# A change to a kernel

A Trainium2 kernel in Tile for eight cores. Each change is traced through the code before it is run; then its result is given, and at the end why.

## The inputs

From the reference program:

~~~python
kernel_name = 'mk_adaln_d1_jaxref_r8_420d3e'
~~~

The reference program's inputs, by name, type and shape, before any split over the cores:

~~~text
L0_attn_hidden_states: bfloat16 [8, 1024, 128]
L0_attn_Wq: bfloat16 [128, 128]
L0_attn_Wk: bfloat16 [128, 128]
L0_attn_Wv: bfloat16 [128, 128]
L0_attn_Wg: bfloat16 [128, 128]
L0_attn_Wo: bfloat16 [128, 128]
L0_attn_lepe_w: bfloat16 [128, 1, 5]
L0_attn_lepe_b: bfloat16 [128]
L0_ffn_Wg: bfloat16 [128, 8]
L0_ffn_bg: bfloat16 [8]
L0_ffn_W1: bfloat16 [8, 128, 256]
L0_ffn_b1: bfloat16 [8, 256]
L0_ffn_W2: bfloat16 [8, 256, 128]
L0_ffn_b2: bfloat16 [8, 128]
L0_c: bfloat16 [8, 128]
L0_wmod: bfloat16 [128, 768]
~~~

## The kernel

This version passes the check below.

~~~python
import numpy as np
import concourse.bass as bass
from concourse import mybir
from concourse.libnrt import PhysicalAddress, get_dma_mask_from_physical, logical_to_physical_core_id
AF = mybir.ActivationFunctionType
AL = mybir.AluOpType
BF = mybir.dt.bfloat16
H = mybir.dt.float16
F32 = mybir.dt.float32
AX = mybir.AxisListType
S, D, NT, NE, HD = 1024, 128, 8, 8, 256
OS = 1.0 / 64
GROUPS = [(0, 4), (4, 6), (6, 8)]
def input_shard_spec():
    b = ("core_a", "core_b", "hbm")
    return {"L0_attn_hidden_states": (b, None, None), "L0_c": (b, None)}
def _tables():
    inv = 1.0 / 10000.0 ** (np.arange(0, 16, 2, dtype=np.float32) / 16)
    pos = np.arange(S, dtype=np.float32)
    ang = pos[:, None] * inv[None, :]
    cos = np.concatenate([np.cos(ang), np.cos(ang)], 1)
    sin = np.concatenate([np.sin(ang), -np.sin(ang)], 1)
    ck = cos.reshape(128, NT * 16)
    sk = sin.reshape(128, NT * 16)
    blk = np.kron(np.eye(8), np.ones((16, 16))) / 64
    hm8 = np.kron(np.eye(8), np.ones((16, 1)))
    perm = np.zeros((128, 128))
    for h in range(8):
        for i in range(8):
            perm[h * 16 + i + 8, h * 16 + i] = -1.0
            perm[h * 16 + i, h * 16 + i + 8] = 1.0
    const = np.concatenate([np.eye(128), ck, sk, blk, hm8, perm], 1).astype(np.float16)
    sin = np.abs(1.0) * np.concatenate([np.sin(ang), np.sin(ang)], 1)
    cq = np.tile(cos.reshape(128, NT, 16).transpose(2, 1, 0).reshape(16, S), (8, 1))
    sq = np.tile(sin.reshape(128, NT, 16).transpose(2, 1, 0).reshape(16, S), (8, 1))
    qtab = (0.25 * np.concatenate([cq, sq], 1)).astype(np.float16)
    return const, qtab
def _swap(ap):
    return ap.rearrange("p j (h t i) -> p j h t i", t=2, i=8)[:, :, :, ::-1, :]
def _body(nc, tc, ins, out, sb, hp, psy, T, bank, mine, const_d, qtab_d):
    P = "L0_attn_"
    Q = "L0_ffn_"
    x = T([128, NT, 128], BF, "x")
    xs = ins[P + "hidden_states"][0].rearrange("(p j) d -> p j d", p=128)
    cst = T([128, 648], H, "cst")
    qtab = T([128, 2, S], H, "qtab")
    ccol = T([128, 1], BF, "ccol")
    wmod = T([128, 768], BF, "wmod")
    wts = {n: T([128, 128], BF, n) for n in ("Wk", "Wv", "Wq", "Wg", "Wo")}
    lw = T([128, 5], BF, "lw")
    lb = T([128, 1], BF, "lb")
    wgate = T([128, NE], BF, "wgate")
    bg = T([128, NE], BF, "bg")
    b1r = T([16, 128], BF, "b1r")
    b2r = T([8, 128], BF, "b2r")
    w1 = T([128, NE, HD], BF, "w1")
    w2r = T([128, 16, 128], BF, "w2r")
    w2 = T([128, 16, 128], H, "w2")
    junk = T([1, 2], F32, "junk")
    ones = T([128, 128], H, "ones")
    wz = T([128, 128], BF, "wz")
    nhalf = T([128, NT], F32, "nhalf")
    hT = T([128, NT, 130], H, "hT")
    vb = T([128, NT, 129], H, "vb")
    vsx = T([128, 136], H, "vsx")
    nc.vector.memset(wz[:], 0.0)
    nc.vector.memset(junk[:], 0.0)
    wtile = [psy.tile([128, 512], F32, name="ps_warm", tag="y")]
    def warm(n, cols=512, ps=None):
        for _ in range(n):
            nc.tensor.matmul((ps or wtile[0])[:, 0:cols], wz[:], wz[:, 0:1].to_broadcast([128, cols]), start=True, stop=True)
    warm(8)
    with nc.allow_non_contiguous_dma(reason="small columns"):
        nc.sync.dma_start(out=x[:], in_=xs)
        nc.scalar.dma_start(out=ccol[:], in_=ins["L0_c"][0:1, :].rearrange("o k -> k o"))
        nc.scalar.dma_start(out=cst[:], in_=const_d[:])
        nc.scalar.activation(junk[:, 1:2], junk[:, 0:1], AF.Gelu)
        nc.sync.dma_start(out=wmod[:], in_=ins["L0_wmod"][:, :])
        for n in ("Wk", "Wv", "Wq", "Wg", "Wo"):
            nc.sync.dma_start(out=wts[n][:], in_=ins[P + n][:, :])
        nc.gpsimd.dma_start(out=lw[:], in_=ins[P + "lepe_w"][:, 0, :])
        nc.gpsimd.dma_start(out=lb[:], in_=ins[P + "lepe_b"][:].rearrange("(k o) -> k o", o=1))
        nc.gpsimd.dma_start(out=b1r[:], in_=ins[Q + "b1"][:, :].rearrange("e (t h) -> (e t) h", t=2))
        nc.gpsimd.dma_start(out=b2r[:], in_=ins[Q + "b2"][:, :])
        nc.sync.dma_start(out=qtab[:], in_=qtab_d[:].rearrange("p (t s) -> p t s", t=2))
        nc.sync.dma_start(out=wgate[:], in_=ins[Q + "Wg"][:, :])
        nc.sync.dma_start(out=bg[:], in_=ins[Q + "bg"][:].unsqueeze(0).to_broadcast([128, NE]))
        nc.sync.dma_start(out=w1[:], in_=ins[Q + "W1"][:, :, :].rearrange("e d h -> d e h"))
        nc.sync.dma_start(out=w2r[:], in_=ins[Q + "W2"][:, :, :].rearrange("e (t h) d -> h (e t) d", t=2))
    nc.vector.memset(ones[:], 1.0 / 128)
    nc.vector.memset(nhalf[:], -0.5)
    nc.vector.memset(hT[:, :, 0:1], 0.0)
    nc.vector.memset(hT[:, :, 129:130], 0.0)
    nc.vector.memset(vb[:, :, 128:129], 1.0)
    nc.vector.memset(vsx[:, 128:136], float(S))
    ident = cst[:, 0:128]
    ck = cst[:, 128:256].rearrange("p (j i) -> p j i", j=NT)
    sk = cst[:, 256:384].rearrange("p (j i) -> p j i", j=NT)
    blk = cst[:, 384:512]
    hm8 = cst[:, 512:520]
    perm = cst[:, 520:648]
    chalf = T([128, 1], F32, "chalf")
    th = T([128, 1], F32, "th")
    sil = T([128, 1], F32, "sil")
    shl = T([128, 2], BF, "shl")
    nc.scalar.mul(chalf[:], ccol[:], 0.5)
    nc.scalar.activation(th[:], ccol[:], AF.Tanh, scale=0.5)
    nc.scalar.activation(sil[:], th[:], AF.Identity, scale=chalf[:], bias=chalf[:])
    nc.scalar.activation(shl[:, 0:1], th[:], AF.Identity, scale=chalf[:], bias=chalf[:])
    nc.scalar.activation(shl[:, 1:2], shl[:, 0:1], AF.Identity, scale=-1.0, bias=sil[:])
    st = T([128, NT, 6], F32, "st")
    mv = T([128, NT, 2], F32, "mv")
    ve = T([128, NT], F32, "ve")
    rs = T([128, NT], F32, "rs")
    xn = T([128, NT, 128], H, "xn")
    def bn(*js):
        for j in js:
            nc.vector.bn_stats(st[:, j, :], x[:, j, :])
    def ag(*js):
        for j in js:
            nc.vector.bn_aggr(mv[:, j, :], st[:, j, :])
    def ep(j):
        sl = slice(j, j + 2)
        nc.vector.tensor_scalar(ve[:, sl], mv[:, sl, 1], 1e-5, None, op0=AL.add)
        nc.gpsimd.tensor_tensor(rs[:, sl], ve[:, sl], nhalf[:, sl], op=AL.pow)
    bn(0, 1, 2)
    ag(0, 1)
    bn(3)
    ep(0)
    bn(4)
    ag(2, 3)
    bn(5)
    ep(2)
    bn(6)
    ag(4, 5)
    bn(7)
    ep(4)
    wkvT = T([128, 256], H, "wkvT")
    wqgT = T([128, 384], H, "wqgT")
    wvl = T([128, 640], H, "wvl")
    woT = T([128, 128], H, "woT")
    modc = T([128, 6], F32, "modc")
    gbb = T([128, 129], F32, "gbb")
    ps_mod = bank("ps_mod")
    for i in range(6):
        for t in range(2):
            nc.tensor.matmul(ps_mod[:, i:i + 1], wmod[:, i * 128:(i + 1) * 128], shl[:, t:t + 1], start=(t == 0), stop=(t == 1))
    for t in range(2):
        nc.tensor.matmul(ps_mod[:, 128:256], shl[:, t:t + 1].to_broadcast([128, 128]), wmod[:, 640:768], start=(t == 0), stop=(t == 1))
    ps_w = bank("ps_w")
    nc.tensor.matmul(ps_w[:, 0:128], wts["Wk"][:], ident, start=True, stop=True)
    nc.tensor.matmul(ps_w[:, 128:256], wts["Wv"][:], ident, start=True, stop=True)
    ps_wq = bank("ps_wq")
    nc.tensor.matmul(ps_wq[:, 0:128], wts["Wq"][:], ident, start=True, stop=True)
    nc.tensor.matmul(ps_wq[:, 256:384], wts["Wq"][:], perm, start=True, stop=True)
    nc.tensor.matmul(ps_wq[:, 128:256], wts["Wg"][:], ident, start=True, stop=True)
    b1c = T([128, 16], F32, "b1c")
    ps_b = bank("ps_b")
    nc.tensor.matmul(ps_b[:, 0:16], b1r[:], ident[0:16, 0:16], start=True, stop=True)
    nc.scalar.copy(modc[:], ps_mod[:, 0:6])
    ca1 = T([128, 1], F32, "ca1")
    cb1 = T([128, 1], F32, "cb1")
    nc.scalar.add(ca1[:], modc[:, 1:2], 1.0)
    nc.scalar.copy(wkvT[:], ps_w[:, 0:256])
    nc.scalar.copy(gbb[:, 0:128], ps_mod[:, 128:256])
    nc.scalar.copy(gbb[:, 128:129], ps_mod[:, 2:3])
    nc.scalar.add(cb1[:], modc[:, 4:5], 1.0)
    sa, sbc = modc[:, 0:1], modc[:, 3:4]
    def as4(ps):
        return ps[:].rearrange("p (j t) -> p j t", j=4)
    ps_t, ps_k, ps_vv = {}, {}, {}
    def xnm(*js):
        for j in js:
            nc.vector.tensor_scalar(xn[:, j, :], x[:, j, :], mv[:, j, 0:1], rs[:, j:j + 1], op0=AL.subtract, op1=AL.mult)
    hs = T([128, 4], F32, "hs")
    hsh = T([128, 3], H, "hsh")
    def ln_t(k, j0, j1):
        ps = bank("ps_t")
        for i in range(j0, j1):
            nc.tensor.matmul(ps[:, (i - j0) * 128:(i - j0 + 1) * 128], xn[:, i, :], ident, start=True, stop=True)
        nc.scalar.activation(hT[:, j0:j1, 1:129], ps[:, 0:(j1 - j0) * 128].rearrange("p (j t) -> p j t", t=128),
                             AF.Identity, bias=sa, scale=ca1[:], accum_out=hs[:, k:k + 1])
    kb = T([128, NT, 128], H, "kb")
    kc = T([128, NT, 128], H, "kc")
    ks = T([128, NT, 128], H, "ks")
    def kv_mm(hf):
        ps_k[hf] = bank("ps_k")
        ps_vv[hf] = bank("ps_vv")
        for i in range(4):
            nc.tensor.matmul(ps_k[hf][:, i * 128:(i + 1) * 128], hT[:, hf * 4 + i, 1:129], wkvT[:, 0:128], start=True, stop=True)
        for i in range(4):
            nc.tensor.matmul(ps_vv[hf][:, i * 128:(i + 1) * 128], hT[:, hf * 4 + i, 1:129], wkvT[:, 128:256], start=True, stop=True)
    def k_rope(hf, direct=False):
        sl = slice(hf * 4, hf * 4 + 4)
        src = as4(ps_k[hf]) if direct else kb[:, sl, :]
        nc.vector.tensor_tensor(kc[:, sl, :].rearrange("p j (h i) -> p j h i", i=16), src.rearrange("p j (h i) -> p j h i", i=16),
                                ck[:, sl, :].unsqueeze(2).to_broadcast([128, 4, 8, 16]), op=AL.mult)
        for t in range(2):
            kih = src.rearrange("p j (h t i) -> p j h t i", t=2, i=8)[:, :, :, t, :]
            ksh = ks[:, sl, :].rearrange("p j (h t i) -> p j h t i", t=2, i=8)[:, :, :, 1 - t, :]
            nc.vector.tensor_tensor(ksh, kih, sk[:, sl, t * 8:t * 8 + 8].unsqueeze(2).to_broadcast([128, 4, 8, 8]), op=AL.mult)
    qb = T([128, 2, S], H, "qb")
    qcs = T([128, 2, S], H, "qcs")
    gT = T([128, S], H, "gT")
    ps_q = {}
    def q_mm(hf, t, direct=False):
        ps_q[hf, t] = bank("ps_q")
        w = wqgT[:, 0:128] if t == 0 else wqgT[:, 256:384]
        cs = slice(hf * 512, hf * 512 + 512)
        nc.tensor.matmul(ps_q[hf, t][:], w, hT[:, hf * 4:hf * 4 + 4, 1:129], start=True, stop=True)
        if direct:
            nc.vector.tensor_tensor(qcs[:, t, cs], ps_q[hf, t][:], qtab[:, t, cs], op=AL.mult)
        else:
            nc.scalar.copy(qb[:, t, cs], ps_q[hf, t][:])
    def q_rope(hf, t, eng):
        cs = slice(hf * 512, hf * 512 + 512)
        eng.tensor_tensor(qcs[:, t, cs], qb[:, t, cs], qtab[:, t, cs], op=AL.mult)
    nc.scalar.copy(wqgT[:], ps_wq[:, 0:384])
    nc.scalar.copy(b1c[:], ps_b[:, 0:16])
    lwf = T([128, 5], F32, "lwf")
    lbf = T([128, 1], F32, "lbf")
    nc.scalar.mul(lwf[:], lw[:], OS)
    nc.scalar.mul(lbf[:], lb[:], OS)
    warm(2)
    xnm(0, 1)
    ag(6, 7)
    xnm(2)
    ep(6)
    xnm(3)
    ln_t(0, 0, 4)
    xnm(4, 5)
    ln_t(1, 4, 6)
    warm(2)
    xnm(6, 7)
    ln_t(2, 6, 8)
    kv_mm(0)
    k_rope(0, True)
    kv_mm(1)
    nc.scalar.copy(vb[:, 0:4, 0:128], as4(ps_vv[0]))
    nc.scalar.copy(kb[:, 4:8, :], as4(ps_k[1]))
    nc.scalar.copy(vb[:, 4:8, 0:128], as4(ps_vv[1]))
    nc.vector.tensor_copy(hsh[:], hs[:, 0:3])
    k_rope(1)
    q_mm(0, 0, True)
    gab = T([128, 129], F32, "gab")
    gsg = T([128, 129], F32, "gsg")
    gcl = T([128, 129], F32, "gcl")
    gbv = T([128, 128], H, "gbv")
    dga = T([128, 128], H, "dga")
    dlw = T([128, 5, 128], H, "dlw")
    b2s = T([8, 128], H, "b2s")
    g = nc.gpsimd
    for t in (2, 1, 3, 0, 4):
        g.tensor_scalar(dlw[:, t, :], ident, lwf[:, t:t + 1], None, op0=AL.mult)
    g.tensor_scalar(gab[:], gbb[:], 0.25, None, op0=AL.max)
    g.tensor_scalar(gcl[:], gbb[:], -0.25, None, op0=AL.min)
    g.tensor_scalar(gsg[:], gbb[:], 0.0, None, op0=AL.is_ge)
    g.tensor_tensor(gab[:], gab[:], gcl[:], op=AL.subtract)
    g.tensor_tensor(gab[:], gab[:], gsg[:], op=AL.mult)
    g.tensor_tensor(gcl[:], gcl[:], gab[:], op=AL.add)
    g.tensor_scalar(dga[:], ident, gcl[:, 128:129], 1.0 / OS, op0=AL.mult, op1=AL.mult)
    g.tensor_scalar(gbv[:], gcl[:, 0:128], 1.0, None, op0=AL.mult)
    ps_s = bank("ps_s")
    ps_v = bank("ps_v")
    def kv_sum(*js):
        for j in js:
            nc.tensor.matmul(ps_s[:, 0:129], kc[:, j, :], vb[:, j, :], start=(j == 0), stop=False)
            nc.tensor.matmul(ps_s[:, 0:129], ks[:, j, :], vb[:, j, :], start=False, stop=(j == 7))
    ps_g = {0: psy.tile([128, 512], F32, name="ps_g", tag="y")}
    ps_wl = bank("ps_wl")
    ps_wo = psy.tile([128, 512], F32, name="ps_wo", tag="y")
    nc.tensor.matmul(ps_g[0][:], wqgT[:, 128:256], hT[:, 0:4, 1:129], start=True, stop=True)
    kv_sum(0, 1, 2, 3)
    nc.tensor.matmul(ps_wl[:], wts["Wv"][:], dlw[:, 0:4, :], start=True, stop=True)
    nc.tensor.matmul(ps_wo[:, 0:128], wts["Wv"][:], dlw[:, 4, :], start=True, stop=True)
    nc.scalar.copy(wvl[:, 0:512], ps_wl[:])
    nc.scalar.copy(wvl[:, 512:640], ps_wo[:, 0:128])
    q_mm(0, 1)
    kv_sum(4, 5, 6, 7)
    for k in range(3):
        nc.tensor.matmul(ps_v[:, 0:128], hsh[:, k:k + 1].to_broadcast([128, 128]), wkvT[:, 128:256], start=(k == 0), stop=(k == 2))
    kvx = T([128, 136], H, "kvx")
    nc.scalar.mul(vsx[:, 0:128], ps_v[:, 0:128], 1.0 / 64)
    nc.vector.tensor_tensor(kvx[:, 0:128], ps_s[:, 0:128], blk, op=AL.mult)
    nc.vector.tensor_tensor(kvx[:, 128:136], hm8, ps_s[:, 128:129].to_broadcast([128, 8]), op=AL.mult)
    q_rope(0, 1, nc.vector)
    nc.scalar.copy(gT[:, 0:512], ps_g[0][:])
    def gate_mm(hf):
        ps_g[hf] = bank("ps_g")
        nc.tensor.matmul(ps_g[hf][:], wqgT[:, 128:256], hT[:, hf * 4:hf * 4 + 4, 1:129], start=True, stop=True)
        nc.scalar.copy(gT[:, hf * 512:hf * 512 + 512], ps_g[hf][:])
    x2 = T([128, NT, 128], F32, "x2")
    h2T = T([128, S], H, "h2T")
    xn2 = T([128, NT, 128], H, "xn2")
    st2 = T([128, NT, 6], F32, "st2")
    mv2 = T([128, NT, 2], F32, "mv2")
    ve2 = T([128, NT], F32, "ve2")
    rs2 = T([128, NT], F32, "rs2")
    rden = T([128, NT, 8], F32, "rden")
    ot = T([128, NT, 128], H, "ot")
    oT = T([128, S], H, "oT")
    top = T([128, NT, 8], F32, "top")
    msk = T([128, NT, 8], F32, "msk")
    z = T([128, NT, 8], F32, "z")
    en = T([128, NT, 2, 8], F32, "en")
    ez = T([128, NT, 8], F32, "ez")
    ed = T([128, NT, 8], F32, "ed")
    lgs = {}
    sm = T([128, NT, 2], F32, "sm")
    gts = T([128, NT, 8], H, "gts")
    gTr = T([8, S], H, "gTr")
    gB = T([128, NE, S], H, "gB")
    v = nc.vector
    ps_l, ps_n, ps_o, ps_t2 = {}, {}, {}, {}
    def rng(hf):
        return slice(hf * 4, hf * 4 + 4), slice(hf * 512, hf * 512 + 512), [(i, hf * 4 + i) for i in range(4)]
    def lepe(hf, part=None):
        if part in (None, 0):
            ps_l[hf] = psy.tile([128, 512], F32, name="ps_l", tag="y")
        segs = []
        for dl in (0, -1, 1, -2, 2):
            j = hf * 4
            while j < hf * 4 + 4:
                carry = (j + dl) // 8
                e = j
                while e < hf * 4 + 4 and (e + dl) // 8 == carry:
                    e += 1
                segs.append((dl, j, e, carry))
                j = e
        for n, (dl, j, e, carry) in enumerate(segs):
            if part is not None and part != (abs(dl) > 1):
                continue
            j0 = j + dl - 8 * carry
            i0, i1 = j - hf * 4, e - hf * 4
            nc.tensor.matmul(ps_l[hf][:, i0 * 128:i1 * 128], wvl[:, (dl + 2) * 128:(dl + 3) * 128],
                             hT[:, j0:j0 + e - j, 1 + carry:129 + carry], start=(n == 0), stop=False)
    def num(hf):
        for a in range(2):
            ps_n[hf, a] = bank("ps_n")
            po2 = ps_n[hf, a][:].rearrange("p (i e) -> p i e", i=2)[:, :, 0:136]
            nc.tensor.matmul(po2, ones[:], vsx[:].unsqueeze(1).to_broadcast([128, 2, 136]), start=True, stop=False)
            for i in range(2):
                j = hf * 4 + a * 2 + i
                po = ps_n[hf, a][:, i * 256:i * 256 + 136]
                nc.tensor.matmul(po, qcs[:, 0, j * 128:(j + 1) * 128], kvx[:], start=False, stop=False)
                nc.tensor.matmul(po, qcs[:, 1, j * 128:(j + 1) * 128], kvx[:], start=False, stop=(i == 1))
    def n4(hf, a):
        return ps_n[hf, a][:].rearrange("p (j e) -> p j e", j=2), slice(hf * 4 + a * 2, hf * 4 + a * 2 + 2)
    def recip(hf):
        for a in range(2):
            ps, s2 = n4(hf, a)
            v.reciprocal(rden[:, s2, :], ps[:, :, 128:136])
    def otm(hf, parts=(0, 1)):
        for a in parts:
            ps, s2 = n4(hf, a)
            v.tensor_tensor(ot[:, s2, :].rearrange("p j (h i) -> p j h i", i=16),
                            ps[:, :, 0:128].rearrange("p j (h i) -> p j h i", i=16),
                            rden[:, s2, :].unsqueeze(3).to_broadcast([128, 2, 8, 16]), op=AL.mult)
    def ott(hf):
        for ii in range(4):
            nc.tensor.matmul(ps_l[hf][:, ii * 128:(ii + 1) * 128], ot[:, hf * 4 + ii, :], ident, start=False, stop=(ii == 3))
    def oTm(hf):
        sl, cs, js = rng(hf)
        v.scalar_tensor_tensor(oT[:, cs], ps_l[hf][:], lbf[:], gT[:, cs], op0=AL.add, op1=AL.mult)
    def wo(hf):
        sl, cs, js = rng(hf)
        ps_o[hf] = bank("ps_o")
        nc.tensor.matmul(ps_o[hf][:], ident, x[:, sl, :], start=True, stop=False)
        for i, j in js:
            nc.tensor.matmul(ps_o[hf][:, i * 128:(i + 1) * 128], oT[:, j * 128:(j + 1) * 128], woT[:], start=False, stop=(i == 3))
    def bn2(hf):
        sl, cs, js = rng(hf)
        for js2 in ((js[0:2], js[2:4]) if hf == 0 else (js,)):
            s2 = slice(js2[0][1], js2[-1][1] + 1)
            for i, j in js2:
                yield v.bn_stats(st2[:, j, :], x2[:, j, :] if hf else ps_o[hf][:, i * 128:(i + 1) * 128])
            if js2[-1][0] == 3 and hf == 0:
                nc.scalar.copy(x2[:, sl, :], ps_o[hf][:].rearrange("p (j d) -> p j d", j=4))
            for i, j in js2:
                yield v.bn_aggr(mv2[:, j, :], st2[:, j, :])
            yield v.tensor_scalar(ve2[:, s2], mv2[:, s2, 1], 1e-5, None, op0=AL.add)
            nc.gpsimd.tensor_tensor(rs2[:, s2], ve2[:, s2], nhalf[:, s2], op=AL.pow)
    def norm2(hf, i0=0, i1=4):
        for i in range(i0, i1):
            j = hf * 4 + i
            (g if j == 7 else v).tensor_scalar(xn2[:, j, :], x2[:, j, :], mv2[:, j, 0:1], rs2[:, j:j + 1], op0=AL.subtract, op1=AL.mult)
    def norm2t(hf, i0=0, i1=4, act=False):
        pa = bank("ps_t2")
        for i in range(i0, i1):
            nc.tensor.matmul(pa[:, i * 128:(i + 1) * 128], xn2[:, hf * 4 + i, :], ident, start=True, stop=True)
        o = h2T[:, hf * 512 + i0 * 128:hf * 512 + i1 * 128]
        if act:
            nc.scalar.activation(o, pa[:, i0 * 128:i1 * 128], AF.Identity, bias=sbc, scale=cb1[:])
        else:
            v.tensor_scalar(o, pa[:, i0 * 128:i1 * 128], cb1[:], sbc, op0=AL.mult, op1=AL.add)
    def logits(hf):
        sl, cs, js = rng(hf)
        ps_lg = bank("ps_lg")
        nc.tensor.matmul(ps_lg[:, 0:32].rearrange("p (j h) -> p j h", h=8), ident, bg[:].unsqueeze(1).to_broadcast([128, 4, 8]), start=True, stop=False)
        for i, j in js:
            nc.tensor.matmul(ps_lg[:, i * 8:i * 8 + 8], h2T[:, j * 128:(j + 1) * 128], wgate[:], start=False, stop=(i == 3))
        lgs[hf] = ps_lg[:, 0:32].rearrange("p (j h) -> p j h", h=8)
    def route(hf):
        sl, cs, js = rng(hf)
        lg = lgs[hf]
        for i, j in js:
            yield v.max(top[:, j, :], lg[:, i, :])
        yield v.tensor_tensor(z[:, sl, :], lg, top[:, sl, 0:1].to_broadcast([128, 4, 8]), op=AL.subtract)
        yield v.tensor_tensor(msk[:, sl, :], lg, top[:, sl, 1:2].to_broadcast([128, 4, 8]), op=AL.is_ge)
    def tanh(hf):
        sl = slice(hf * 4, hf * 4 + 4)
        nc.scalar.activation(ez[:, sl, :], z[:, sl, :], AF.Tanh, scale=0.1)
    def route2(hf):
        sl, cs, js = rng(hf)
        yield v.tensor_scalar(ed[:, sl, :], ez[:, sl, :], -1.0, 1.0, op0=AL.mult, op1=AL.add)
        yield v.reciprocal(ed[:, sl, :], ed[:, sl, :])
        yield v.scalar_tensor_tensor(en[:, sl, 0, :], ez[:, sl, :], 1.0, ed[:, sl, :], op0=AL.add, op1=AL.mult)
        yield v.tensor_tensor(en[:, sl, 1, :], en[:, sl, 0, :], msk[:, sl, :], op=AL.mult)
        yield v.tensor_reduce(sm[:, sl, :], en[:, sl, :, :], axis=AX.X, op=AL.add)
        yield v.scalar_tensor_tensor(sm[:, sl, 0], sm[:, sl, 0], 1e-9, sm[:, sl, 1], op0=AL.mult, op1=AL.add)
        yield v.reciprocal(sm[:, sl, 0], sm[:, sl, 0])
        yield v.tensor_tensor(gts[:, sl, :], en[:, sl, 1, :], sm[:, sl, 0:1].to_broadcast([128, 4, 8]), op=AL.mult)
    def run(*gens):
        gens = list(gens)
        while gens:
            for gen in list(gens):
                if next(gen, None) is None:
                    gens.remove(gen)
    def route3(hf):
        sl, cs, js = rng(hf)
        ps_gt = bank("ps_gt")
        for i, j in js:
            nc.tensor.matmul(ps_gt[0:8, i * 128:(i + 1) * 128], gts[:, j, :], ident, start=True, stop=True)
        v.tensor_copy(gTr[:, cs], ps_gt[0:8, :])
        for e in range(NE):
            nc.sync.dma_start(out=gB[:, e, cs], in_=gTr[e:e + 1, cs].unsqueeze(1).to_broadcast([1, 128, 512]))
    hh, hgs, ps_y = {}, {}, {}
    phs = {}
    def up(hf, u):
        sl, cs, js = rng(hf)
        e, t = u // 2, u % 2
        phs[hf, u] = bank("ps_h")
        nc.tensor.matmul(phs[hf, u][:], w1[:, e, t * 128:(t + 1) * 128], h2T[:, cs], start=True, stop=True)
    def gelu(hf, u):
        hh[hf, u] = hp.tile([128, 512], H, name="hh", tag="hh", bufs=24)
        nc.scalar.activation(hh[hf, u][:], phs[hf, u][:], AF.Gelu, bias=b1c[:, u:u + 1])
    def hgm(hf, u):
        cs = slice(hf * 512, hf * 512 + 512)
        e = u // 2
        hgs[hf, u] = hp.tile([128, 512], H, name="hg", tag="hg", bufs=10)
        eng = g if u % 4 == 1 and (hf == 0 or u < 8) else v
        eng.tensor_tensor(hgs[hf, u][:], hh[hf, u][:], gB[:, e, cs], op=AL.mult)
    def down(hf, u, first, last):
        sl, cs, js = rng(hf)
        if first:
            ps_y[hf] = psy.tile([128, 512], F32, name="ps_y", tag="y")
            for i, j in js:
                nc.tensor.matmul(ps_y[hf][:, i * 128:(i + 1) * 128], gTr[:, j * 128:(j + 1) * 128], b2s[:], start=(i == 0), stop=False)
        for i, j in js:
            nc.tensor.matmul(ps_y[hf][:, i * 128:(i + 1) * 128], hgs[hf, u][:, i * 128:(i + 1) * 128], w2[:, u, :], start=False, stop=(last and i == 3))
    def fin(t0, t1):
        hf = t0 // 4
        cs = slice(t0 * 128, t1 * 128)
        ys = slice((t0 - hf * 4) * 128, (t1 - hf * 4) * 128)
        v.tensor_tensor(mine[:, cs].rearrange("p (j d) -> p j d", d=128),
                        ps_y[hf][:, ys].rearrange("p (j d) -> p j d", d=128), x2[:, t0:t1, :], op=AL.add)
    def own(hf):
        cs = slice(hf * 512, hf * 512 + 512)
        eng = nc.scalar if hf else nc.sync
        eng.dma_start(out=out[0].rearrange("(p j) d -> p (j d)", p=128)[:, cs], in_=mine[:, cs])
    def scale_w2(ts):
        for t in ts:
            g.tensor_tensor(w2[:, t * 2:t * 2 + 2, :], w2r[:, t * 2:t * 2 + 2, :],
                            gbv[:].unsqueeze(1).to_broadcast([128, 2, 128]), op=AL.mult)
    scale_w2(range(0, 1))
    g.tensor_tensor(b2s[:], b2r[:], gbv[0:8, :], op=AL.mult)
    lepe(0, 0)
    num(0)
    q_mm(1, 0)
    q_mm(1, 1)
    lepe(0, 1)
    recip(0)
    otm(0)
    ott(0)
    ps_wo2 = bank("ps_wo2")
    nc.tensor.matmul(ps_wo2[:, 0:128], wts["Wo"][:], dga[:], start=True, stop=True)
    nc.scalar.copy(woT[:], ps_wo2[:, 0:128])
    q_rope(1, 0, v)
    oTm(0)
    wo(0)
    q_rope(1, 1, v)
    num(1)
    gate_mm(1)
    lepe(1)
    run(bn2(0))
    scale_w2(range(1, 8))
    recip(1)
    otm(1)
    wt2 = bank("ps_warm2")
    warm(2, 512, wt2)
    ott(1)
    norm2(0, 0, 2)
    norm2t(0, 0, 2, True)
    norm2(0, 2, 4)
    norm2t(0, 2, 4)
    warm(1, 512, wt2)
    oTm(1)
    up(0, 0)
    logits(0)
    wo(1)
    up(0, 1)
    wtile[0] = psy.tile([128, 512], F32, name="ps_warm", tag="y")
    cast = [
        (0.1, lambda: (run(route(0)), tanh(0), nc.scalar.copy(x2[:, 4:8, :], ps_o[1][:].rearrange("p (j d) -> p j d", j=4)))),
        (0.75, lambda: run(route2(0), bn2(1))),
        (3.4, lambda: route3(0)),
        (4.1, lambda: norm2(1)),
        (5.0, lambda: norm2t(1)),
        (5.9, lambda: (logits(1), run(route(1)))),
        (7.35, lambda: tanh(1)),
    ]
    rt = route2(1)
    def chain(n):
        for _ in range(n):
            next(rt)
    dv, pool = 7.0, 7.0
    for hf in range(2):
        done = []
        for u in range(16):
            ready = 0.58 * (hf * 16 + u + 1) + 0.3
            ready = max(ready, (7.0 if hf == 0 else 12.9) + 0.55 * (u // 2))
            if u % 4 == 1 and (hf == 0 or u < 8):
                t = max(pool, ready)
                pool = e = t + 1.15
            else:
                if hf == 0 and u in (2, 3, 4):
                    dv = max(dv, 7.8)
                    cast.append((dv, lambda n={2: 3, 3: 3, 4: 2}[u]: chain(n)))
                    dv += 0.5
                if hf == 0 and u == 6:
                    cast.append((dv - 0.2, lambda: route3(1)))
                    dv += 0.7
                if hf == 1 and u == 7:
                    cast.append((dv, lambda: (fin(0, 4), own(0))))
                    dv += 0.6
                t = max(dv, ready)
                dv = e = t + 0.335
            cast.append((t, lambda hf=hf, u=u: hgm(hf, u)))
            done.append((e + 0.1, u))
        done.sort()
        for t, u in done:
            cast.append((t, lambda hf=hf, u=u, f=(u == done[0][1]), l=(u == done[-1][1]): down(hf, u, f, l)))
    end = max(c[0] for c in cast)
    for k in range(32):
        if k > 1:
            cast.append((0.571 * (k - 4) + 0.05, lambda k=k: (up(k // 16, k % 16), warm(1, 256) if k < 12 else None)))
        cast.append((0.571 * k, lambda k=k: gelu(k // 16, k % 16)))
    for _, f in sorted(cast, key=lambda c: c[0]):
        f()
    fin(4, 6)
    fin(6, 8)
    own(1)
def kernel(tc, ins, outs):
    nc = tc.nc
    out = outs[0]
    P = "L0_attn_"
    Q = "L0_ffn_"
    const_np, qtab_np = _tables()
    const_d = nc.inline_tensor(const_np, name="const_tab")
    qtab_d = nc.inline_tensor(qtab_np, name="q_tab")
    with (
        tc.sbuf_pool(name="sb", bufs=1) as sb,
        tc.sbuf_pool(name="hp", bufs=4) as hp,
        tc.psum_pool(name="psy", bufs=2) as psy,
        tc.psum_pool(name="psb", bufs=6) as psb,
    ):
        def T(shape, dt, name):
            return sb.tile(shape, dt, name=name)
        def bank(name):
            return psb.tile([128, 512], F32, name=name, tag="b")
        every = T([128, 8, S], BF, "every")
        mine = T([128, S], BF, "mine")
        with tc.manual_schedule():
            _body(nc, tc, ins, out, sb, hp, psy, T, bank, mine, const_d, qtab_d)
        with tc.collective(replica_groups=[list(range(8))], shared_outs=[every[:]], sems=len(GROUPS)) as cc:
            for arm in tc.SwitchCoreId([mybir.EngineType.Pool, mybir.EngineType.SP], n=128):
                rank = arm.logical % 8
                root = arm.logical - rank
                dst = logical_to_physical_core_id(root, arm.node_id_4, trn_type="TRN2")
                if rank != 0:
                    pa = PhysicalAddress.from_phys(dst, node_id=arm.node_id_4)
                    mask = get_dma_mask_from_physical(arm.pa.phys, dst)
                    for g, (t0, t1) in enumerate(GROUPS):
                        cc.remote_dma(every[:, rank, t0 * 128:t1 * 128], mine[:, t0 * 128:t1 * 128],
                                      remote_sem=cc.sems[g], pid=pa.pnc, routing_id=pa.rid, dma_engine_mask=mask)
                else:
                    cc.wait_entry_barrier(synchronizes=[every[:]])
                    n = 0
                    for r in range(1, 8):
                        s = logical_to_physical_core_id(root + r, arm.node_id_4, trn_type="TRN2")
                        n += bin(get_dma_mask_from_physical(s, dst)).count("1")
                    for g, (t0, t1) in enumerate(GROUPS):
                        cc.wait_inc(cc.sems[g], n, acquire=[every[:, :, t0 * 128:t1 * 128]])
                        nc.sync.dma_start(out=out[1:8].rearrange("r (p j) d -> p r (j d)", p=128)[:, :, t0 * 128:t1 * 128],
                                          in_=every[:, 1:8, t0 * 128:t1 * 128])
~~~

## The check

Each version is built for the chip and then run in the instruction-level simulator with its race detector on. The run must end, and the outputs must be finite and agree with the reference within bounds. A version can fail by a data race, a semaphore race, a deadlock, NaN or inf, wrong values, a read of memory that it has not written, or a refusal by the build. The simulator fills memory that was never written with NaN and refuses most reads of bytes that still belong to an earlier tile. Tile gives a tile its slot at its first write; tiles of one tag take their slots in the order in which the code first writes them, while other ready work may be reordered; a deadlock over slots is found when the kernel is built.

## Change 1, to the kernel above

~~~diff
--- before.py
+++ after.py
@@ -308,6 +308,7 @@
     lgs = {}
     sm = T([128, NT, 2], F32, "sm")
     gts = T([128, NT, 8], H, "gts")
+    gtf = T([128, NT, 8], F32, "gtf")
     gTr = T([8, S], H, "gTr")
     gB = T([128, NE, S], H, "gB")
     v = nc.vector
@@ -384,15 +385,21 @@
         for i in range(i0, i1):
             j = hf * 4 + i
             (g if j == 7 else v).tensor_scalar(xn2[:, j, :], x2[:, j, :], mv2[:, j, 0:1], rs2[:, j:j + 1], op0=AL.subtract, op1=AL.mult)
-    def norm2t(hf, i0=0, i1=4, act=False):
-        pa = bank("ps_t2")
+    pas = {}
+    def norm2t_mm(hf, i0=0, i1=4):
+        pas[hf] = bank("ps_t2")
         for i in range(i0, i1):
-            nc.tensor.matmul(pa[:, i * 128:(i + 1) * 128], xn2[:, hf * 4 + i, :], ident, start=True, stop=True)
+            nc.tensor.matmul(pas[hf][:, i * 128:(i + 1) * 128], xn2[:, hf * 4 + i, :], ident, start=True, stop=True)
+    def norm2t_cp(hf, i0=0, i1=4, act=False):
+        pa = pas[hf]
         o = h2T[:, hf * 512 + i0 * 128:hf * 512 + i1 * 128]
         if act:
             nc.scalar.activation(o, pa[:, i0 * 128:i1 * 128], AF.Identity, bias=sbc, scale=cb1[:])
         else:
             v.tensor_scalar(o, pa[:, i0 * 128:i1 * 128], cb1[:], sbc, op0=AL.mult, op1=AL.add)
+    def norm2t(hf, i0=0, i1=4, act=False):
+        norm2t_mm(hf, i0, i1)
+        norm2t_cp(hf, i0, i1, act)
     def logits(hf):
         sl, cs, js = rng(hf)
         ps_lg = bank("ps_lg")
@@ -419,6 +426,7 @@
         yield v.tensor_reduce(sm[:, sl, :], en[:, sl, :, :], axis=AX.X, op=AL.add)
         yield v.scalar_tensor_tensor(sm[:, sl, 0], sm[:, sl, 0], 1e-9, sm[:, sl, 1], op0=AL.mult, op1=AL.add)
         yield v.reciprocal(sm[:, sl, 0], sm[:, sl, 0])
+        yield v.tensor_tensor(gtf[:, sl, :], en[:, sl, 1, :], sm[:, sl, 0:1].to_broadcast([128, 4, 8]), op=AL.mult)
         yield v.tensor_tensor(gts[:, sl, :], en[:, sl, 1, :], sm[:, sl, 0:1].to_broadcast([128, 4, 8]), op=AL.mult)
     def run(*gens):
         gens = list(gens)
@@ -426,14 +434,16 @@
             for gen in list(gens):
                 if next(gen, None) is None:
                     gens.remove(gen)
-    def route3(hf):
-        sl, cs, js = rng(hf)
-        ps_gt = bank("ps_gt")
-        for i, j in js:
-            nc.tensor.matmul(ps_gt[0:8, i * 128:(i + 1) * 128], gts[:, j, :], ident, start=True, stop=True)
-        v.tensor_copy(gTr[:, cs], ps_gt[0:8, :])
-        for e in range(NE):
+    def gT_mm(hf):
+        ps_gt[hf] = bank("ps_gt")
+        for i, j in rng(hf)[2]:
+            nc.tensor.matmul(ps_gt[hf][0:8, i * 128:(i + 1) * 128], gts[:, j, :], ident, start=True, stop=True)
+    def gT_cp(hf, e0):
+        sl, cs, js = rng(hf)
+        v.tensor_copy(gTr[:, cs], ps_gt[hf][0:8, :])
+        for e in range(e0, NE):
             nc.sync.dma_start(out=gB[:, e, cs], in_=gTr[e:e + 1, cs].unsqueeze(1).to_broadcast([1, 128, 512]))
+    ps_gt, ps_e = {}, {}
     hh, hgs, ps_y = {}, {}, {}
     phs = {}
     def up(hf, u):
@@ -444,20 +454,27 @@
     def gelu(hf, u):
         hh[hf, u] = hp.tile([128, 512], H, name="hh", tag="hh", bufs=24)
         nc.scalar.activation(hh[hf, u][:], phs[hf, u][:], AF.Gelu, bias=b1c[:, u:u + 1])
-    def hgm(hf, u):
+    def hgm(hf, u, eng):
         cs = slice(hf * 512, hf * 512 + 512)
-        e = u // 2
         hgs[hf, u] = hp.tile([128, 512], H, name="hg", tag="hg", bufs=10)
-        eng = g if u % 4 == 1 and (hf == 0 or u < 8) else v
-        eng.tensor_tensor(hgs[hf, u][:], hh[hf, u][:], gB[:, e, cs], op=AL.mult)
-    def down(hf, u, first, last):
-        sl, cs, js = rng(hf)
-        if first:
-            ps_y[hf] = psy.tile([128, 512], F32, name="ps_y", tag="y")
-            for i, j in js:
-                nc.tensor.matmul(ps_y[hf][:, i * 128:(i + 1) * 128], gTr[:, j * 128:(j + 1) * 128], b2s[:], start=(i == 0), stop=False)
-        for i, j in js:
+        eng.tensor_tensor(hgs[hf, u][:], hh[hf, u][:], gB[:, u // 2, cs], op=AL.mult)
+    def y_init(hf):
+        ps_y[hf] = psy.tile([128, 512], F32, name="ps_y", tag="y")
+        for i, j in rng(hf)[2]:
+            nc.tensor.matmul(ps_y[hf][:, i * 128:(i + 1) * 128], gTr[:, j * 128:(j + 1) * 128], b2s[:], start=(i == 0), stop=False)
+    def down(hf, u, last):
+        for i in range(4):
             nc.tensor.matmul(ps_y[hf][:, i * 128:(i + 1) * 128], hgs[hf, u][:, i * 128:(i + 1) * 128], w2[:, u, :], start=False, stop=(last and i == 3))
+    def edown(hf, u, own_bank):
+        e, t = u // 2, u % 2
+        if t == 0:
+            ps_e[hf, e] = psy.tile([128, 512], F32, name="ps_e", tag="y") if own_bank else bank("ps_e")
+        for i in range(4):
+            nc.tensor.matmul(ps_e[hf, e][:, i * 128:(i + 1) * 128], hh[hf, u][:, i * 128:(i + 1) * 128], w2[:, u, :],
+                             start=(t == 0 and i == 0), stop=(t == 1 and i == 3))
+    def eacc(hf, e, i):
+        j = hf * 4 + i
+        v.scalar_tensor_tensor(x2[:, j, :], ps_e[hf, e][:, i * 128:(i + 1) * 128], gtf[:, j, e:e + 1], x2[:, j, :], op0=AL.mult, op1=AL.add)
     def fin(t0, t1):
         hf = t0 // 4
         cs = slice(t0 * 128, t1 * 128)
@@ -509,54 +526,87 @@
     logits(0)
     wo(1)
     up(0, 1)
-    wtile[0] = psy.tile([128, 512], F32, name="ps_warm", tag="y")
-    cast = [
-        (0.1, lambda: (run(route(0)), tanh(0), nc.scalar.copy(x2[:, 4:8, :], ps_o[1][:].rearrange("p (j d) -> p j d", j=4)))),
-        (0.75, lambda: run(route2(0), bn2(1))),
-        (3.4, lambda: route3(0)),
-        (4.1, lambda: norm2(1)),
-        (5.0, lambda: norm2t(1)),
-        (5.9, lambda: (logits(1), run(route(1)))),
-        (7.35, lambda: tanh(1)),
-    ]
-    rt = route2(1)
-    def chain(n):
-        for _ in range(n):
-            next(rt)
-    dv, pool = 7.0, 7.0
+    tasks, HOP = {}, 0.12
+    def add(name, eng, cost, deps, prio, fn=None, alloc=None, lag=HOP):
+        tasks[name] = [eng, cost, deps, prio, fn, alloc, lag]
+    def seq(gen, name, costs, first, prio, n=None):
+        dep = first
+        for i, c in enumerate(costs):
+            add(f"{name}{i}", "v", c, dep, prio, lambda: next(gen))
+            dep = [f"{name}{i}"]
+    K = {0: 4, 1: 3}
+    POOL = {0: (9, 13), 1: (7, 9, 11, 13)}
+    add("g_start", "g", 1.6, [], 0)
+    add("wo1", "x", 0.05, [], 0)
+    seq(route(0), "ra", (0.08, 0.08, 0.08, 0.08, 0.1, 0.1), [], 0)
+    add("th0", "a", 0.12, ["ra4"], -1, lambda: tanh(0))
+    add("x2c", "a", 0.48, ["wo1"], 0.5, lambda: nc.scalar.copy(x2[:, 4:8, :], ps_o[1][:].rearrange("p (j d) -> p j d", j=4)))
+    seq(route2(0), "rb", (0.09, 0.27, 0.1, 0.1, 0.14, 0.08, 0.09, 0.1, 0.1), ["th0"], 0)
+    seq(bn2(1), "bn", (0.2,) * 4 + (0.075,) * 4 + (0.07,), ["x2c"], 1)
+    add("pow1", "g", 1.0, ["bn8"], 0)
+    for i in range(4):
+        add(f"xn{i}", "g" if i == 3 else "v", 0.76 if i == 3 else 0.256, ["pow1"], 2, lambda i=i: norm2(1, i, i + 1))
+    add("h2", "p", 0.27, [f"xn{i}" for i in range(4)], -2, lambda: norm2t_mm(1), alloc="h2c")
+    add("h2c", "v", 0.72, ["h2"], 1, lambda: norm2t_cp(1))
+    add("lg", "p", 0.15, ["h2c"], -2, lambda: logits(1), alloc="rc5")
+    seq(route(1), "rc", (0.08, 0.08, 0.08, 0.08, 0.1, 0.1), ["lg"], 1)
+    add("th1", "a", 0.12, ["rc4"], -1, lambda: tanh(1))
+    seq(route2(1), "rd", (0.09, 0.27, 0.1, 0.1, 0.14, 0.08, 0.09, 0.1, 0.1), ["th1"], 1)
     for hf in range(2):
-        done = []
+        gat = ("rb8", "rd8")[hf]
+        add(f"gt{hf}", "p", 0.27, [gat], -1, lambda hf=hf: gT_mm(hf), alloc=f"gc{hf}")
+        add(f"gc{hf}", "v", 0.6, [f"gt{hf}"], 1, lambda hf=hf: gT_cp(hf, K[hf]))
+        add(f"yi{hf}", "p", 0.27, [f"gc{hf}"] + ([f"ea0,1,{i}" for i in range(4)] if hf == 0 else []), 50, lambda hf=hf: y_init(hf))
+        downs = []
         for u in range(16):
-            ready = 0.58 * (hf * 16 + u + 1) + 0.3
-            ready = max(ready, (7.0 if hf == 0 else 12.9) + 0.55 * (u // 2))
-            if u % 4 == 1 and (hf == 0 or u < 8):
-                t = max(pool, ready)
-                pool = e = t + 1.15
+            k, e = hf * 16 + u, u // 2
+            if k > 1:
+                add(f"up{k}", "p", 0.263, (["h2c"] if hf else []) + [f"ge{k - 5}"] * (k > 6), k - 3, lambda hf=hf, u=u: up(hf, u), alloc=f"ge{k}")
+            add(f"ge{k}", "a", 0.571, [f"up{k}"] if k > 1 else [], k, lambda hf=hf, u=u: gelu(hf, u))
+            if e < K[hf]:
+                own_bank = (hf == 0 and e < 2)
+                add(f"ed{k}", "p", 0.265, [f"ge{k}"] + ([f"ed{k - 1}"] if u % 2 else []), k + 1,
+                    lambda hf=hf, u=u, o=own_bank: edown(hf, u, o), alloc=None if own_bank or u % 2 else f"ea{hf},{e},3")
+                if u % 2:
+                    for i in range(4):
+                        add(f"ea{hf},{e},{i}", "v", 0.2, [f"ed{k}", gat], 3 + k, lambda hf=hf, e=e, i=i: eacc(hf, e, i))
             else:
-                if hf == 0 and u in (2, 3, 4):
-                    dv = max(dv, 7.8)
-                    cast.append((dv, lambda n={2: 3, 3: 3, 4: 2}[u]: chain(n)))
-                    dv += 0.5
-                if hf == 0 and u == 6:
-                    cast.append((dv - 0.2, lambda: route3(1)))
-                    dv += 0.7
-                if hf == 1 and u == 7:
-                    cast.append((dv, lambda: (fin(0, 4), own(0))))
-                    dv += 0.6
-                t = max(dv, ready)
-                dv = e = t + 0.335
-            cast.append((t, lambda hf=hf, u=u: hgm(hf, u)))
-            done.append((e + 0.1, u))
-        done.sort()
-        for t, u in done:
-            cast.append((t, lambda hf=hf, u=u, f=(u == done[0][1]), l=(u == done[-1][1]): down(hf, u, f, l)))
-    end = max(c[0] for c in cast)
-    for k in range(32):
-        if k > 1:
-            cast.append((0.571 * (k - 4) + 0.05, lambda k=k: (up(k // 16, k % 16), warm(1, 256) if k < 12 else None)))
-        cast.append((0.571 * k, lambda k=k: gelu(k // 16, k % 16)))
-    for _, f in sorted(cast, key=lambda c: c[0]):
-        f()
+                add(f"B{hf},{e}", "x", 3.1 + 0.55 * (e - K[hf]), [f"gc{hf}"], 0, lag=0)
+                on_pool = u in POOL[hf]
+                add(f"hg{k}", "g" if on_pool else "v", 1.11 if on_pool else 0.335, [f"ge{k}", f"B{hf},{e}"], 4 + k,
+                    lambda hf=hf, u=u, eng=(g if on_pool else v): hgm(hf, u, eng))
+                downs.append(k)
+        for k in downs:
+            add(f"dn{k}", "p", 0.265, [f"hg{k}", f"yi{hf}"], k + 2, lambda hf=hf, k=k: down(hf, k % 16, left.remove(k) or not any(d // 16 == hf for d in left)))
+        if hf == 0:
+            add("fin", "v", 0.6, [f"dn{k}" for k in downs] + [f"ea0,{e},{i}" for e in range(K[0]) for i in range(4)], 20, lambda: (fin(0, 4), own(0)))
+    left = [k for k in range(32) if f"dn{k}" in tasks]
+    ring = ["", "", "ge0", "ra5", "x2c", "ge1"]
+    free, ends, order = {}, {}, []
+    while len(ends) < len(tasks):
+        best = None
+        for name, (eng, cost, deps, prio, fn, alloc, lag) in tasks.items():
+            if name in ends:
+                continue
+            need = list(deps) + ([ring[-6]] if alloc and ring[-6] else [])
+            if any(d not in ends for d in need):
+                continue
+            ready = max([ends[d] + (lag if tasks[d][0] != "v" or eng != "v" else 0.1) for d in need], default=0.0)
+            start = ready if eng == "x" else max(ready, free.get(eng, 0.0))
+            key = (round(max(start, 0.0), 2), prio)
+            if best is None or key < best[0]:
+                best = (key, name, start)
+        _, name, start = best
+        eng, cost, deps, prio, fn, alloc, lag = tasks[name]
+        ends[name] = start + cost
+        if eng != "x":
+            free[eng] = start + cost
+        if alloc:
+            ring.append(alloc)
+        if fn:
+            order.append((start, len(order), fn))
+    for _, _, fn in sorted(order):
+        fn()
     fin(4, 6)
     fin(6, 8)
     own(1)
~~~

### Trace

1. The diff in order.
   - `gtf = T([128, NT, 8], F32, "gtf")` adds 256 bytes per partition.
   - `norm2t` is split into `norm2t_mm` and `norm2t_cp` through the dict `pas`, tag "b".
   - `route2` gains a yield that writes `gtf`, so it has nine.
   - `route3` becomes `gT_mm` and `gT_cp(hf, e0)`. The broadcasts into `gB` start at expert `e0`.
   - `hgm` takes its engine as an argument. `down` loses its first part to `y_init`, tag "y".
   - `edown` and `eacc` are new: ungated down products in `ps_e` (tag "y" or "b"), then a gated add into `x2`.
   - The timed `cast` list becomes a table `tasks`, ordered by a small list scheduler, with a `ring` of six bank releases. The late `ps_warm` tile goes, and so do the `warm(1, 256)` calls beside `up`.

2. `norm2t` for half 0. The two calls `norm2t(0, 0, 2, True)` and `norm2t(0, 2, 4)` each allocate a bank, store it in `pas[0]` and read it at once in `norm2t_cp`. The second overwrites only the dict entry, after the first copy has been emitted. This is the same instruction sequence as before.

3. Does `ring` match the tag "b" order? The last six banks first written before the table are `ps_t2`, `ps_t2`, `ps_h` (u=0), `ps_lg`, `ps_o[1]`, `ps_h` (u=1). The list reads `["", "", "ge0", "ra5", "x2c", "ge1"]`: two copies already emitted, then gelu 0, the last read of the logits, the copy of `ps_o[1]`, gelu 1. It agrees. Each new allocation requires `ring[-6]` to be in `ends`, so a reuse is emitted after the last reader of the bank it replaces. No slot cycle appears in tag "b".

4. Tag "y", two slots. `ps_l[0]` and `ps_l[1]` are last read by `oTm(0)` and `oTm(1)`, both emitted earlier. Then come `ps_e[0,0]`, `ps_e[0,1]`, `ps_y[0]`, `ps_y[1]`. `yi0` depends on `ea0,1,0..3`. The `ps_e[0,0]` readers `ea0,0,*` have lower priority numbers than `ea0,1,*` and earlier inputs. `ps_y[1]` needs only a slot freed by earlier-emitted vector work. No cycle shows here.

5. The accumulation flags of `edown`. For expert 0, u=0, i=0 carries `start=True`; i=1..3 and all of u=1 carry `start=False`. The Trainium skill's PSUM page states that the first matmul clears the written bits over the whole bank, and a later matmul without it overwrites where the bit is clear and adds where it is set. Columns 128..511 are therefore overwritten at u=0 and added to at u=1. `ed{k}` depends on `ed{k-1}` for odd u, so the order holds.

6. `eacc` operands: VectorE, one PSUM tensor input, scalar `gtf[:, j, e:e+1]` in fp32, and `x2` in SBUF. The form is legal with one PSUM tensor. `gtf` is written at the eighth yield of `route2` and `gts` at the ninth; the dependency is `gat`, which is "rb8" or "rd8". The writer comes before the reader.

7. `hgm` and `gB`. K = {0: 4, 1: 3}: half 0 broadcasts experts 4..7 and gates u = 8..15; half 1 broadcasts 3..7 and gates u = 6..15. Each `hg{k}` needs `e >= K[hf]`, so every `gB` slice read is one that `gT_cp` wrote. The flag `left.remove(k) or not any(...)` evaluates `None or ...`, so only the last emitted down of a half gets `stop=True`.

8. Do the `seq` counts exhaust each generator's work? `route` yields four `v.max`, then `z`, then `msk`: six, with six costs and nothing after the last yield. `route2` yields nine, with nine costs and nothing after the last yield. Both close.

9. `bn2(1)`. With hf = 1, `js2` takes the single value `js`, four pairs. The yields are four `bn_stats`, four `bn_aggr`, and one `tensor_scalar` into `ve2[:, s2]`: nine. The costs `(0.2,) * 4 + (0.075,) * 4 + (0.07,)` also number nine, so tasks `bn0` to `bn8` call `next(gen)` nine times. The ninth call executes the `ve2` instruction and stops inside `yield v.tensor_scalar(ve2[:, s2], ...)`. The line after it is `nc.gpsimd.tensor_tensor(rs2[:, s2], ve2[:, s2], nhalf[:, s2], op=AL.pow)`, which is not a yield and runs only on a tenth `next`.

10. Does anything make the tenth call? The next task is `add("pow1", "g", 1.0, ["bn8"], 0)`. Its `fn` keeps the default `None`, and the emission loop has `if fn: order.append(...)`, so `pow1` occupies time in the model and emits nothing. In the old code `run(route2(0), bn2(1))` called `next(gen, None)` until it returned None, which did execute the trailing pow. `seq` has no such final call, and closing a suspended Python generator does not run the statements after its yield.

11. Who else writes `rs2[:, 4:8]`? `run(bn2(0))` still exhausts half 0; there `s2` is 0:2 and then 2:4. No other line writes `rs2`, and `T` gives it its own single-buffer tile. Columns 4..7 are never written.

12. The readers: `xn0` to `xn3` call `norm2(1, i, i + 1)`, with j = 4..7 and scalar operand `rs2[:, j:j + 1]`. For j=4 VectorE reads `rs2[:, 4:5]`; for j=7 GpSimd reads `rs2[:, 7:8]`. Both reads are of bytes no instruction has written, on every schedule. The simulator holds NaN there.

13. Remaining places. `gtf` growth is small. `hg` has 10 buffers for 8 + 10 tiles, with the downs of half 0 emitted as their gates arrive, so no cycle shows. `fin(0, 4)` depends on all downs and `ea` adds of half 0. The half 1 adds are emitted before the closing `fin(4, 6)`. Each closes on its listed dependency.

14. Weighing. The pool, bank and flag changes hold as traced. The missing pow for half 1 is certain: the ninth yield suspends `bn2(1)` and `pow1` carries no function. The first thing met is a read of the unwritten `rs2[:, 4:8]` in `norm2(1)`. The forecast is a failure by a read of never-written memory, with a NaN report as the nearest alternative label.

Verdict before the run: it reads memory that it has not written, or goes out of bounds (chance of passing: 3 in 100).

### Result

The version read memory that it had not written, or went out of bounds.

~~~text
concourse.bass_interp.WorkerFailure: Worker process crashed during simulation: 1 (exit code 1), 2 (exit code 1), 3 (exit code 1), 4 (exit code 1), 5 (exit code 1), 6 (exit code 1), 7 (exit code 1), 8 (exit code 1)
Worker 1 raised RuntimeError: Attempt to read data for sbuf tensor rs2_386 (id: 76) accessed memory that's uninitialized
(The other workers' errors are in this exception's `raised`, and on stderr.)
~~~

## Trying a fix

Steps 9 to 12 found it: the message's `rs2_386` is `rs2`, whose columns 4 to 7 stay unwritten because the pow after the ninth yield of `bn2(1)` never runs. Task `pow1` must emit that instruction, where the scheduler already reserves its place before `xn0` to `xn3`.

~~~diff
--- before.py
+++ after.py
@@ -544,5 +544,5 @@
     seq(route2(0), "rb", (0.09, 0.27, 0.1, 0.1, 0.14, 0.08, 0.09, 0.1, 0.1), ["th0"], 0)
     seq(bn2(1), "bn", (0.2,) * 4 + (0.075,) * 4 + (0.07,), ["x2c"], 1)
-    add("pow1", "g", 1.0, ["bn8"], 0)
+    add("pow1", "g", 1.0, ["bn8"], 0, lambda: nc.gpsimd.tensor_tensor(rs2[:, 4:8], ve2[:, 4:8], nhalf[:, 4:8], op=AL.pow))
     for i in range(4):
         add(f"xn{i}", "g" if i == 3 else "v", 0.76 if i == 3 else 0.256, ["pow1"], 2, lambda i=i: norm2(1, i, i + 1))
~~~

The pow is emitted once, after `bn8` writes `ve2` and before all four `norm2` tasks. The suspended generator never adds a second one. No tile, slot or modelled start changes, and the pool queue gains one instruction whose inputs come earlier in the code. The remaining risk is a fault in the second half that the first read hid; the `gtf`, `gB`, bank and flag orders recount cleanly. Chance of passing: 90 in 100.

The patched version passed the check.

The pass confirms that the unwritten columns were the only fault the check reports here; the version was not run on a chip. The patch cures it: `pow1` now computes `rs2[:, 4:8]` after `bn8` and before `xn0` to `xn3`, and nothing of the change is given up. The pow inside `bn2` still serves half 0, so the formula and its columns now stand in two places that must be kept alike.

## Why change 1 failed

The rule that decides is Python's, read from the code: statements after a generator's last `yield` run only if it is resumed once more. `seq` resumes once per listed cost, and `fn=None` makes a task a time entry alone. Before the change, `run(route2(0), bn2(1))` resumed until `next(gen, None)` gave None, and that last resume executed the pow.

On a chip the missing pow would normalise half 1 with whatever the SBUF bytes held, so results would be wrong there too (not run).

The trace in hindsight. The forecast before the first run was right. Steps 9 to 12 decided it, and they hold. Step 2 holds as well: each `norm2t` call for half 0 emits its copy before the next call replaces `pas[0]`.

In step 4 the priority numbers are printed (`3 + k`, so 4 for `ea0,0,*` against 6 for `ea0,1,*`), but the resulting order was not run through the scheduler by hand. The pass of the patched version settles the doubts about flags and the gated adds for the simulator only; the doubt about a deadlock over slots is settled when the kernel is built.

To carry over. When a generator formerly run to exhaustion is stepped a fixed number of times, list the statements after its last `yield` and find the call that executes them; a scheduler task without a function emits nothing.
